# A change to a kernel

A Trainium2 kernel in raw Bass. Each change is traced through the code before it is run; then its result is given, and at the end why.

## The inputs

From the reference program:

~~~python
kernel_name = 'mk_gnn_resnorm_d2_gnn_r32_5c9825'
~~~

The reference program's inputs, by name, type and shape:

~~~text
x: float32 [96, 1024]
src: int32 [3168]
dst: int32 [3168]
edge_type_5: int32 [3168]
L0_gnn_edge_type_weights: float32 [4]
L0_gnn_wq: float32 [1024, 1024]
L0_gnn_bq: float32 [1024]
L0_gnn_wk: float32 [1024, 1024]
L0_gnn_bk: float32 [1024]
L0_gnn_wv: float32 [1024, 1024]
L0_gnn_bv: float32 [1024]
L0_gnn_wiq: float32 [1024, 1024]
L0_gnn_biq: float32 [1024]
L0_gnn_wik: float32 [1024, 1024]
L0_gnn_bik: float32 [1024]
L0_gnn_wiv: float32 [1024, 1024]
L0_gnn_biv: float32 [1024]
L0_gnn_wo: float32 [1024, 1024]
L0_gnn_bo: float32 [1024]
L1_gnn_W: float32 [1024, 1024]
L1_gnn_a: float32 [1, 2048]
~~~

## The kernel

This version passes the check below. Parts that the changes do not touch are left out, as marked.

~~~python
import concourse.bass as bass
from concourse import mybir
from contextlib import ExitStack
def build(nc, x, src, dst, edge_type_5, etw, wq, bq, wk, bk, wv, bv, wiq, biq, wik, bik, wiv, biv, wo, bo,
          gat_w, gat_a, out):
    f32, bf16, i32 = mybir.dt.float32, mybir.dt.bfloat16, mybir.dt.int32
    ALU, ACT, AX = mybir.AluOpType, mybir.ActivationFunctionType, mybir.AxisListType
    N, F = x.shape
    P = 128
    KC = F // P
    HEADS, HD = 16, F // 16
    HALF = F // 2
    SCALE = HD ** -0.5
    E = src.shape[0]
    EP = P
    EC = (E + EP - 1) // EP
    FULL = E // EP
    EG = 4
    KEY_GROUPS = [(c, min(EG, EC - c)) for c in range(0, EC, EG)]
    DG = 5
# ... lines 21 to 28 stand in the diff
    TPM = F // TR
    NRAW, NWT = 6, 6
    STREAM = [wq, wk, wiq, wik, wv, wiv, wo]
# ... lines 32 to 44 stand in the diff
    ctx = ExitStack()
    with ctx:
        def sb(name, shape, dt=f32):
            return ctx.enter_context(nc.sbuf_tensor(name, shape, dt))
        def ps(name):
            return ctx.enter_context(nc.psum_tensor(name, [P, 512], f32))
        def sem(name):
# ... lines 52 to 58 stand in the diff
        qT = sb("qT", [P, KC, N])
        kT = sb("kT", [P, KC, N])
# ... lines 61 to 64 left out
        late = sb("late", [P, HEADS * N + 2 * F])
        probsT_all = late[:, 0:HEADS * N].rearrange("p (h n) -> p h n", h=HEADS)
# ... lines 67 to 78 stand in the diff
        biasT = sb("biasT", [P, NB * KC])
# ... lines 80 to 90 left out
        chunk_exp = sb("chunk_exp", [EP, EC], i32)
        chunk_scale_i = sb("chunk_scale_i", [EP, EC], i32)
# ... lines 93 to 101 left out
        absentT = sb("absentT", [N, N])
# ... lines 103 to 106 left out
        z_sum = sb("z_sum", [N, N])
        z_leaky = sb("z_leaky", [N, N])
# ... lines 109 to 124 stand in the diff
        v2 = v2_mixed[0:N, 0, :]
        mixed = v2_mixed[0:N, 1, :]
        x_band = scratch[0:N, :]
        junk = scratch
# ... lines 129 to 136 stand in the diff
        y2 = probs[:, :, :].rearrange("p h n -> p (h n)")[:, 0:F]
        final = probsT[:, :, :].rearrange("p h n -> p (h n)")[:, 0:F]
# ... lines 139 to 146 stand in the diff
        first_in = [[sem(f"first_in{tile}{j}") for j in range(2)] for tile in range(HALVED_LOADS)]
        gat_w_in = [sem(f"gat_w_in{g}") for g in range(4)]
        gat_a_in, out_done = sem("gat_a_in"), sem("out_done")
        gat_a_cols_ready, gat_a_spread = sem("gat_a_cols_ready"), sem("gat_a_spread")
        wt_ready, tile_done = sem("wt_ready"), sem("tile_done")
        acc_read, wide_read = sem("acc_read"), sem("wide_read")
# ... lines 153 to 161 left out
        keys_apart_ready, chunk_exp_ready, chunk_scale_ready = (
            sem("keys_apart_ready"), sem("chunk_exp_ready"), sem("chunk_scale_ready"))
        etw_pre, etw_ln, mask_ready = sem("etw_pre"), sem("etw_ln"), sem("mask_ready")
        scores_psum, masked_ready, probs_ready, probsT_psum, probsT_ready = (
            sem("scores_psum"), sem("masked_ready"), sem("probs_ready"), sem("probsT_psum"),
            sem("probsT_ready"))
        mix_psum, mixed_ready, oT_psum, oT_ready = (
# ... lines 169 to 193 stand in the diff
            return (head // 2) % 2
# ... lines 195 to 213 left out
        def load_bands(queue, tile, bands):
            m, slot, rows = matrix_of(tile), tile % NRAW, tile_rows(tile)
            if tile >= NRAW:
                queue.wait_ge(wt_ready, 2 * (tile - NRAW + 1))
            for a in bands:
                to = raw[32 * a:32 * a + 32, slot, :].rearrange("p (c i) -> p c i", c=8)
                if m == T_WIV:
                    for pair in range(2):
                        queue.dma_start(to[:, 4 * pair:4 * pair + 4, :],
                                        head_rows(tile, pair)[:, :, 256 * a:256 * a + 256]
                                        ).then_inc(raw_in[slot], 16)
                else:
                    queue.dma_start(to, rows[:, :, 256 * a:256 * a + 256]).then_inc(raw_in[slot], 16)
# ... lines 227 to 232 left out
        def load_gat_w(queue, g, bands):
            gw = gat_w.rearrange("(a k b) n -> a b k n", a=4, k=KC)
# ... lines 235 to 244 stand in the diff
            sp.dma_start(x_nodes[0:N // 2, :], x[0:N // 2, :]).then_inc(x_in, 16)
            for tile in range(HALVED_LOADS):
# ... lines 247 to 253 stand in the diff
                sp.dma_start(out[:, cols], final[:, cols]).then_inc(out_done, 16)
            sp.wait_ge(out_done, 32)
        @block.gpsimd
        def _(pool):
            links = [0]
            def link(ins):
                links[0] += 1
                ins.then_inc(pool_chain, 1)
                pool.wait_ge(pool_chain, links[0])
# ... lines 263 to 268 stand in the diff
            for m, b in ((4, biq), (5, bik)):
# ... lines 270 to 285 left out
            pool.dma_start(edge_rows_i[LOW + FULL:LOW + EC, 0, 0:E - FULL * EP], dst[FULL * EP:E].rearrange(
# ... lines 287 to 297 stand in the diff
            link(nc.gpsimd.tensor_copy(own_place[LOW:2 * LOW, :], ident[LOW:2 * LOW, LOW:2 * LOW]))
            link(nc.gpsimd.tensor_copy(own_weight[LOW:2 * LOW, :], ident[LOW:2 * LOW, LOW:2 * LOW]))
# ... lines 300 to 332 left out
            link(nc.gpsimd.tensor_tensor(edge_work[:, 4, :], edge_work[:, 4, :], edge_work[:, 3, :], ALU.mult))
            pool.wait_ge(dst_hot_ready, EC // DG)
# ... lines 335 to 355 stand in the diff
        @block.scalar
        def _(act):
            links = [0]
            def link(ins):
                links[0] += 1
                ins.then_inc(act_chain, 1)
                act.wait_ge(act_chain, links[0])
# ... lines 363 to 367 left out
            for g in range(2):
                act.wait_ge(xT_psum, g + 1)
                nc.scalar.activation(xT[:, 4 * g:4 * g + 4, :], misc[g][:, 0:4 * N].rearrange(
# ... lines 371 to 378 stand in the diff
            dest = {T_WQ: (qT, 0), T_WK: (kT, 1), T_WIQ: (q2T, 4), T_WIK: (k2T, 5), T_WV: (vT, 2)}
            def evacuate(tile, turn):
                act.wait_ge(tile_done, tile + 1)
# ... lines 382 to 388 left out
                last.then_inc(acc_read, 1)
            def exps(b):
                act.wait_ge(masked_ready, BANK_ORDER.index(b) + 1)
                for hh in HEADS_OF[b]:
# ... lines 393 to 404 stand in the diff
                                                bias=edge_cols[:, 1, DG * g + j:DG * g + j + 1])
                link(last)
                ins = nc.scalar.activation(dst_hot[:, DG * g:DG * g + DG, :], apart[:, :, :], ACT.Relu, scale=-1.0, bias=1.0)
                ins.then_inc(dst_hot_ready, 1)
# ... lines 409 to 414 left out
            def evacuate_v2(half):
                act.wait_ge(tile_done, T_WIV + 2 * half + 2)
                nc.scalar.activation(v2[:, half * HALF:(half + 1) * HALF], wide[half][0:N, :], ACT.Copy
                                     ).then_inc(wide_read, 1)
            for tile in range(T_WIV):
                evacuate(tile, tile)
                if tile == 2:
                    act.wait_ge(edge_psum, 1)
                    nc.scalar.activation(edge_cols[:, :, :], misc[3][0:EP, 0:4 * EC].rearrange(
# ... lines 424 to 431 stand in the diff
                for g in DST_GROUPS.get(tile, ()):
                    place_dst(g)
                if tile == 12:
# ... lines 435 to 464 stand in the diff
                nc.scalar.activation(elu_e[:, cols], z_banks[piece][0:N, 0:width(piece)], ACT.Exp, scale=col(INV)
# ... lines 466 to 482 stand in the diff
        @block.vector
        def _(dve):
            links = [0]
            def link(ins):
                links[0] += 1
                ins.then_inc(dve_chain, 1)
                dve.wait_ge(dve_chain, links[0])
# ... lines 490 to 527 left out
            def build_mask():
# ... lines 529 to 533 left out
                for w in range(4):
                    link(nc.vector.tensor_scalar(weight_term[:, :], mask_part[:, :], float(w),
                                                 etw_soft[:, w:w + 1], ALU.is_equal, ALU.mult))
                    ins = nc.vector.tensor_tensor(mask[:, :], mask[:, :], weight_term[:, :], ALU.add)
                    if w < 3:
                        link(ins)
                    else:
# ... lines 541 to 547 stand in the diff
                for hh in HEADS_OF[b]:
                    s = slot_of(hh)
                    last = nc.vector.scalar_tensor_tensor(
                        out=probs[:, hh, :], in0=misc[b][0:N, s * N:(s + 1) * N], scalar=SCALE,
                        in1=mask[:, :], op0=ALU.mult, op1=ALU.add)
                link(last)
                heads = probs[:, HEADS_OF[b][0]:HEADS_OF[b][-1] + 1:4, :]
                nc.vector.tensor_reduce(col(NMAX + 4 * b, 4), heads, AX.X, ALU.max, negate=True
                                        ).then_inc(masked_ready, 1)
            def statistics(parts):
# ... lines 558 to 563 left out
                nc.vector.tensor_scalar(col(VEPS), col(AGG + 1), EPS, None, ALU.add).then_inc(var_ready, 1)
            dve.wait_ge(x_in, 32)
# ... lines 566 to 582 stand in the diff
                heads = acc[g][0:N, :].rearrange("p (a e f d) -> p e a f d", a=4, e=2, f=2)
                inv = col(ROWINV + 8 * g, 8).rearrange("p (a e f d) -> p e a f d", a=4, e=2, f=1)
                for e in range(2):
                    nc.vector.tensor_tensor(to[:, e], heads[:, e], inv[:, e].to_broadcast([N, 4, 2, 32]),
                                            ALU.mult).then_inc(mixed_ready, 1)
            def evacuate_oT(g):
                dve.wait_ge(oT_psum, g + 1)
                nc.vector.tensor_tensor(
# ... lines 591 to 604 stand in the diff
                link(nc.vector.reciprocal(col(ROWINV + 8 * g, 8), col(ROWSUM + 8 * g, 8)))
            for tile in range(1, TILES):
                transpose_tile(tile)
                if tile == 2:
                    dve.wait_ge(etw_in, 16)
                    nc.vector.scalar_tensor_tensor(out=etw_a[:, :], in0=etw_all[:, :], scalar=-1.0,
# ... lines 611 to 626 stand in the diff
                if 6 <= tile < 10:
                    for g in range(2 * (tile - 6), min(2 * (tile - 6) + 2, len(KEY_GROUPS))):
                        compare_keys(g)
                if tile == EDGES_AT + 3:
                    read_edges()
# ... lines 632 to 688 stand in the diff
                    dve.wait_ge(elu_done, 2 * piece + 1)
                    link(nc.vector.scalar_tensor_tensor(out=y2[:, cols], in0=elu_e[:, cols], scalar=1.0,
                                                        in1=x1[:, cols], op0=ALU.min, op1=ALU.add))
                    dve.wait_ge(elu_done, 2 * piece + 2)
                    link(nc.vector.scalar_tensor_tensor(out=y2[:, cols], in0=elu_r[:, cols], scalar=-1.0,
# ... lines 694 to 700 stand in the diff
                span = OUT_PARTS[half]
                nc.vector.tensor_scalar(final[:, span], y2[:, span], col(AGG), col(RSTD), ALU.subtract,
                                        ALU.mult).then_inc(final_ready, 1)
        @block.tensor
        def _(pe):
# ... lines 706 to 709 left out
            for k in range(KC):
                last = nc.tensor.transpose(misc[k // 4][:, (k % 4) * N:(k % 4 + 1) * N],
                                           x_band[:, k * P:(k + 1) * P], ident[0:N, 0:N])
                if k % 4 == 3:
                    last.then_inc(xT_psum, 1)
            for _ in range(WARM_UP[1]):
                nc.tensor.matmul(misc[3][:, 0:P], ident[:, :], ident[:, :], start=True, stop=True)
            def transpose_biases():
                pe.wait_ge(bias_in, 16 * 7)
                nc.tensor.transpose(misc[2][:, 0:NB * KC], bias_rows[:, :], ident[0:NB * KC, 0:NB * KC]
# ... lines 720 to 726 stand in the diff
                                               ident[0:EC, 0:EC])
                last = nc.tensor.matmul(misc[3][0:EP, 3 * EC:4 * EC], keys_bf[:, :], own_weight[:, 0:EC],
                                        start=True, stop=True)
                last.then_inc(edge_psum, 1)
            def column_products(tile, rhs):
                turn = tile
                m, slot = matrix_of(tile), tile % NWT
                if turn >= 2:
                    pe.wait_ge(acc_read, turn - 1)
                for j in range(2):
                    pe.wait_ge(wt_ready, 2 * tile + j + 1)
                    for k in range(KC):
                        if tile == 1 and j == 0 and k == KC // 2:
# ... lines 740 to 748 stand in the diff
                pe.wait_ge(wt_ready, 2 * tile + 2)
# ... lines 750 to 767 left out
            for tile in range(T_WIV):
# ... lines 769 to 783 left out
                if tile == EDGES_AT:
# ... lines 785 to 793 left out
                    last.then_inc(edges_psum, 1)
# ... lines 795 to 801 stand in the diff
                        for slot in range(4):
# ... lines 803 to 820 left out
            def transpose_mixed(g):
# ... lines 822 to 826 left out
                last.then_inc(oT_psum, 1)
            def project(t, g, js):
# ... lines 829 to 843 stand in the diff
                    for hh in HEADS_OF[b]:
                        pe.wait_ge(probs_ready, HEAD_ORDER.index(hh) + 1)
                        last = nc.tensor.transpose(misc[b][0:N, slot_of(hh) * N:(slot_of(hh) + 1) * N],
                                                   probs[:, hh, :], ident[0:N, 0:N])
                    last.then_inc(probsT_psum, 1)
# ... lines 849 to 866 left out
            project(3, 0, (0,))
# ... lines 868 to 938 stand in the diff
def kernel(**inputs):
# ... lines 940 to 953 left out
~~~

## The check

Each version is built for the chip and then run in the instruction-level simulator with its race detector on. The run must end, and the outputs must be finite and agree with the reference within bounds. A version can fail by a data race, a semaphore race, a deadlock, NaN or inf, wrong values, a read of memory that it has not written, or a refusal by the build. The simulator fills memory that was never written with NaN and refuses most reads of bytes that still belong to an earlier tile.

## Change 1, to the kernel above

~~~diff
--- before.py
+++ after.py
@@ -21,8 +21,7 @@
     LOW = 32
     EXP0, EXP_STEP, MANTISSA = 78, 4, 23
     WARM_UP = (8, 4)
-    POOL_TURNS = 14
-    POOL_SIDES = [(k, side) for k in range(6) for side in range(2)] + [(6, 1), (7, 1)]
+    PE_COLS = 64
     NEG = -1.0e30
     EPS = 1e-5
     TR = 256
@@ -32,13 +31,12 @@
     TILES = TPM * len(STREAM)
     T_WQ, T_WK, T_WIQ, T_WIK, T_WV, T_WIV, T_WO = [TPM * m for m in range(7)]
     BANDED_OUT = (T_WQ, T_WK, T_WV, T_WO)
-    GAT_W_AFTER = (14, 15, 16, 17)
     BANK_ORDER = (0, 2, 1, 3)
     DST_GROUPS = {3: (0,), 4: (1,), 5: (2,), 6: (3,), 7: (4,)}
     EDGES_AT = 12
     HALVED_LOADS = 3
-    LOADS_AT = {0: (6,), 1: (7,), 2: (8,), 3: (9, 10), 4: (11,), 5: (12,), 6: (13,), 7: (14,), 9: (15,), 10: (16,),
-                12: (17,), 13: (18,), 14: (19,), 15: (20,), 16: (21, 22), 17: (23,), 18: (24,)}
+    SCORES_AT = 16
+    LEAD = 5
     EVEN_BANDS, ODD_BANDS = (0, 1), (2, 3)
     def matrix_of(tile):
         return tile - tile % TPM
@@ -52,7 +50,7 @@
             return ctx.enter_context(nc.semaphore(name))
         raw = sb("raw", [P, NRAW, KC * TR])
         wt = sb("wt", [P, NWT, KC * TR])
-        gat_w_sb = sb("gat_w_sb", [P, KC, 2 + F])
+        w_cols = sb("w_cols", [P, KC, F])
         x_nodes = sb("x_nodes", [N, F])
         scratch = sb("scratch", [P, F])
         xT = sb("xT", [P, KC, N])
@@ -67,12 +65,9 @@
         v2_mixed = late[:, HEADS * N:].rearrange("p (a n) -> p a n", a=2)
         gat_a_all = sb("gat_a_all", [P, 2, F])
         NA = 2 * F // 32
-        wsum = sb("wsum", [P, 3 * P])
-        wa_sum = sb("wa_sum", [P, 2])
-        wa_prod = sb("wa_prod", [P, 2, F])
+        edge_room = sb("edge_room", [P, 2 * F])
         ones = sb("ones", [P, N])
-        mean_rows = sb("mean_rows", [P, N])
-        logit_parts = sb("logit_parts", [N, 4])
+        mean_weight = sb("mean_weight", [P, P])
         ident = sb("ident", [P, P])
         NB = 7
         bias_rows = sb("bias_rows", [NB * KC, P])
@@ -109,16 +104,14 @@
         z_masked = sb("z_masked", [N, N])
         z_exp = sb("z_exp", [N, N])
         attention = sb("attention", [N, N])
-        gat_a_rows = wa_prod[0:NA, 1, F - P:F].rearrange("p (a r) -> p a r", a=4)
+        gat_a_rows = edge_room[0:NA, 2 * F - P:2 * F].rearrange("p (a r) -> p a r", a=4)
         gat_a_cols = small[:, 160:160 + NA]
-        wa = gat_w_sb[:, :, 0:2]
-        w_cols = gat_w_sb[:, :, 2:2 + F]
         src_hot = probs_all[:, :, :].rearrange("p h n -> p (h n)").bitcast(bf16)[:, 0:EC * N].rearrange(
             "p (c n) -> p c n", c=EC)
         dst_pair = late[:, :].bitcast(bf16)[:, 0:EC * 2 * N].rearrange("p (c s n) -> p c s n", c=EC, s=2)
         dst_val = dst_pair[:, :, 0, :]
         dst_hot = dst_pair[:, :, 1, :]
-        keys_apart = wa_prod[:, :, :].rearrange("p a n -> p (a n)").bitcast(bf16)[0:2 * LOW, 0:EC * EP].rearrange(
+        keys_apart = edge_room[:, :].bitcast(bf16)[0:2 * LOW, 0:EC * EP].rearrange(
             "p (c e) -> p c e", c=EC)
         probs = probs_all[0:N, :, :]
         probsT = probsT_all[0:N, :, :]
@@ -129,8 +122,7 @@
         oT = qT
         yT = vT
         x1 = x_nodes
-        x1_banded = scratch[0:N, :]
-        sumsT = kT
+        ycT = kT
         h = v2
         elu_e = mixed
         elu_r = gat_a_all[0:N, 0, :]
@@ -139,8 +131,12 @@
         acc = [ps(f"acc{i}") for i in range(2)]
         wide = [ps(f"wide{i}") for i in range(2)]
         misc = [ps(f"misc{i}") for i in range(4)]
-        z_banks = (wide[0], wide[1], misc[3], misc[2])
-        sums_banks = (misc[0], misc[3])
+        wo_places = ((misc[2], 0), (misc[2], 2 * N), (misc[3], 0), (acc[0], 0))
+        mean_bank = misc[2]
+        h_banks = (misc[0], misc[1], acc[1], acc[0])
+        logit_bank = misc[3]
+        z_banks = (wide[0], wide[1], misc[2], misc[0])
+        degree_bank = acc[1]
         raw_in = [sem(f"raw_in{i}") for i in range(NRAW)]
         x_in, bias_in = sem("x_in"), sem("bias_in")
         edge_in, edge_low_in, etw_in = sem("edge_in"), sem("edge_low_in"), sem("etw_in")
@@ -169,25 +165,20 @@
             sem("mix_psum"), sem("mixed_ready"), sem("oT_psum"), sem("oT_ready"))
         yT_ready, y_psum, var_ready, x1_ready = (
             sem("yT_ready"), sem("y_psum"), sem("var_ready"), sem("x1_ready"))
-        wsum_ready, wa_ready, wa_sum_ready, neg_mean_ready, mean_psum, mean_rows_ready, rstd_ready = (
-            sem("wsum_ready"), sem("wa_ready"), sem("wa_sum_ready"), sem("neg_mean_ready"),
-            sem("mean_psum"), sem("mean_rows_ready"), sem("rstd_ready"))
-        h_psum, h_ready, dots_psum, logits_ready, spread_psum, gexp_in, gexp_out, adj_ready = (
-            sem("h_psum"), sem("h_ready"), sem("dots_psum"), sem("logits_ready"), sem("spread_psum"),
-            sem("gexp_in"), sem("gexp_out"), sem("adj_ready"))
-        wa_prod_ready, wa_dve_ready = sem("wa_prod_ready"), sem("wa_dve_ready")
-        agg_psum, degree_psum, x1_back = sem("agg_psum"), sem("degree_psum"), sem("x1_back")
-        sums_psum, sums_ready = sem("sums_psum"), sem("sums_ready")
+        mean_psum, centred_ready, rstd_ready = sem("mean_psum"), sem("centred_ready"), sem("rstd_ready")
+        h_psum, h_ready, dots_ready, logits_psum, gexp_in, gexp_out, adj_ready = (
+            sem("h_psum"), sem("h_ready"), sem("dots_ready"), sem("logits_psum"), sem("gexp_in"),
+            sem("gexp_out"), sem("adj_ready"))
+        agg_psum, degree_psum = sem("agg_psum"), sem("degree_psum")
         inv_ready, elu_done, final_ready = sem("inv_ready"), sem("elu_done"), sem("final_ready")
         pool_chain, dve_chain, act_chain = sem("pool_chain"), sem("dve_chain"), sem("act_chain")
-        AGG, VEPS, RSTD, NEGM, MHALF, STAT = 0, 2, 3, 4, 5, 96
-        ROWSUM, ROWINV, NMAX, DOTS, AL, INV = 32, 48, 64, 80, 84, 86
+        AGG, VEPS, RSTD, MHALF, STAT = 0, 2, 3, 5, 96
+        ROWSUM, ROWINV, NMAX, DOTS, INV = 32, 48, 64, 80, 88
         def col(c, w=1, p=N):
             return small[0:p, c:c + w]
         PIECES = (slice(0, 3 * P), slice(3 * P, 5 * P), slice(5 * P, 7 * P), slice(7 * P, F))
         OUT_PARTS = (slice(0, 5 * P), slice(5 * P, F))
-        SPLIT = TR - 2
-        PARTS = (slice(0, SPLIT), slice(SPLIT, PIECES[0].stop))
+        W_QUARTERS = (2, 3, 4, 4)
         def width(piece):
             return PIECES[piece].stop - PIECES[piece].start
         def half_of(head):
@@ -235,10 +226,6 @@
             cols = slice(TR * g, TR * g + TR)
             for a in bands:
                 queue.dma_start(w_cols[32 * a:32 * a + 32, :, cols], gw[a, :, :, cols]).then_inc(gat_w_in[g], 16)
-        def load(queue, tile, bands):
-            load_bands(queue, tile, bands)
-            if tile in GAT_W_AFTER:
-                load_gat_w(queue, GAT_W_AFTER.index(tile), bands)
         block = ctx.enter_context(nc.Block())
         @block.sync
         def _(sp):
@@ -247,7 +234,9 @@
                 for j in range(2):
                     load_half(sp, tile, j, EVEN_BANDS)
             for tile in range(HALVED_LOADS, TILES):
-                load(sp, tile, EVEN_BANDS)
+                load_bands(sp, tile, EVEN_BANDS)
+            for g in range(4):
+                load_gat_w(sp, g, EVEN_BANDS)
             for half in range(2):
                 sp.wait_ge(final_ready, half + 1)
                 cols = OUT_PARTS[half]
@@ -263,6 +252,8 @@
             link(nc.gpsimd.memset(ident[:, :], 0.0))
             nc.gpsimd.affine_select(out=ident[:, :], in_=ident[:, :], compare_op=ALU.not_equal, fill=1.0,
                                     base=0, pattern=[[-1, P]], channel_multiplier=1).then_inc(ident_ready, 1)
+            nc.gpsimd.iota(chunk_exp[:, :], pattern=[[EXP_STEP, EC]], base=EXP0, channel_multiplier=0
+                           ).then_inc(chunk_exp_ready, 1)
             for m, b in enumerate((bq, bk, bv, bo)):
                 pool.dma_start(bias_rows[KC * m:KC * m + KC, :].rearrange("k (a d) -> k a d", a=4),
                                b.rearrange("(a k d) -> k a d", a=4, k=KC)).then_inc(bias_in, 16)
@@ -287,11 +278,10 @@
                 "(c e) -> c e", c=1)).then_inc(edge_low_in, 16)
             link(nc.gpsimd.memset(later[:, :], 1.0))
             link(nc.gpsimd.memset(ones[:, :], 1.0))
+            link(nc.gpsimd.memset(mean_weight[:, :], 1.0 / F))
             link(nc.gpsimd.memset(small[:, MHALF:MHALF + 1], -0.5))
             link(nc.gpsimd.memset(spread_weight[0:LOW, :], float(N)))
             link(nc.gpsimd.memset(spread_weight[LOW:2 * LOW, :], 1.0))
-            nc.gpsimd.iota(chunk_exp[:, :], pattern=[[EXP_STEP, EC]], base=EXP0, channel_multiplier=0).then_inc(chunk_exp_ready, 1)
-            pool.wait_ge(chunk_exp_ready, 1)
             link(nc.gpsimd.iota(node_ids[:, :], pattern=[[1, N]], base=0, channel_multiplier=0,
                                 allow_small_or_imprecise_dtypes=True))
             link(nc.gpsimd.tensor_copy(own_place[0:LOW, :], ident[0:LOW, 0:LOW]))
@@ -335,21 +325,6 @@
             nc.gpsimd.tensor_tensor(dst_val, dst_hot,
                                     edge_work[:, 4, :].rearrange("p (c n) -> p c n", n=1)
                                     .to_broadcast([EP, EC, N]), ALU.mult).then_inc(val_ready, 1)
-            pool.wait_ge(gat_a_spread, 2)
-            for g in range(4):
-                pool.wait_ge(gat_w_in[g], 64)
-            for turn, (k, side) in enumerate(POOL_SIDES):
-                if turn >= 2:
-                    pool.wait_ge(wa_ready, turn - 1)
-                nc.gpsimd.tensor_tensor(wa_prod[:, turn % 2, :], w_cols[:, k, :], gat_a_all[:, side, :], ALU.mult
-                                        ).then_inc(wa_prod_ready, 1)
-            link(nc.gpsimd.tensor_tensor(wsum[:, :], w_cols[:, 0, 0:3 * P], w_cols[:, 1, 0:3 * P], ALU.add))
-            for k in range(2, KC):
-                ins = nc.gpsimd.tensor_tensor(wsum[:, :], wsum[:, :], w_cols[:, k, 0:3 * P], ALU.add)
-                if k < KC - 1:
-                    link(ins)
-                else:
-                    ins.then_inc(wsum_ready, 1)
             for turn in range(2):
                 pool.wait_ge(var_ready, turn + 1)
                 nc.gpsimd.tensor_tensor(col(RSTD), col(VEPS), col(MHALF), ALU.pow).then_inc(rstd_ready, 1)
@@ -371,8 +346,8 @@
                     "p (c n) -> p c n", c=4), ACT.Copy).then_inc(xT_ready, 1)
             for j in range(2):
                 load_half(act, 2, j, ODD_BANDS)
-            for tile in range(3, NRAW):
-                load(act, tile, ODD_BANDS)
+            for tile in range(3, 5):
+                load_bands(act, tile, ODD_BANDS)
             act.wait_ge(bias_psum, 1)
             nc.scalar.activation(biasT[:, :], misc[2][:, 0:NB * KC], ACT.Copy).then_inc(bias_ready, 1)
             act.wait_ge(bias_ready, 1)
@@ -393,12 +368,6 @@
                     nc.scalar.activation(probs[:, hh, :], probs[:, hh, :], ACT.Exp,
                                          bias=col(NMAX + 4 * b + slot_of(hh)),
                                          accum_out=col(ROWSUM + place_of(hh))).then_inc(probs_ready, 1)
-            def add_up(turns):
-                for turn in turns:
-                    k, side = POOL_SIDES[turn]
-                    act.wait_ge(wa_prod_ready, turn + 1)
-                    nc.scalar.activation(wa_prod[:, turn % 2, :], wa_prod[:, turn % 2, :], ACT.Copy,
-                                         accum_out=wa[:, k, side:side + 1]).then_inc(wa_ready, 1)
             def place_dst(g):
                 for j in range(DG):
                     last = nc.scalar.activation(apart[:, j, :], node_ids[:, :], ACT.Square, scale=-1.0,
@@ -424,8 +393,7 @@
                         "p (k c) -> p k c", k=4), ACT.Copy).then_inc(edge_cols_ready, 1)
                     nc.scalar.activation(gat_a_cols[:, :], misc[3][:, P:P + NA], ACT.Copy
                                          ).then_inc(gat_a_cols_ready, 1)
-                for later_tile in LOADS_AT.get(tile, ()):
-                    load(act, later_tile, ODD_BANDS)
+                load_bands(act, tile + LEAD, ODD_BANDS)
                 if tile == 3:
                     act.wait_ge(edge_cols_ready, 1)
                     act.wait_ge(pool_const, 1)
@@ -435,30 +403,17 @@
                     act.wait_ge(etw_pre, 1)
                     link(nc.scalar.activation(etw_a[:, :], etw_a[:, :], ACT.Exp))
                     nc.scalar.activation(etw_a[:, :], etw_a[:, :], ACT.Ln, bias=1.0).then_inc(etw_ln, 1)
-                if tile == 17:
-                    add_up((0,))
-                if tile == 18:
-                    exps(0)
-                    add_up((1,))
-            exps(2)
-            load(act, T_WO + 1, ODD_BANDS)
-            add_up((2,))
-            exps(1)
-            add_up((3,))
-            exps(3)
-            load(act, T_WO + 2, ODD_BANDS)
-            add_up((4,))
+            for i, b in enumerate(BANK_ORDER):
+                exps(b)
+                if i > 0:
+                    load_bands(act, T_WO + i, ODD_BANDS)
+            evacuate_v2(0)
             evacuate_probsT((0, 2))
-            evacuate_v2(0)
-            load(act, T_WO + 3, ODD_BANDS)
-            add_up((5, 6, 7))
+            load_gat_w(act, 0, ODD_BANDS)
             evacuate_probsT((1, 3))
-            add_up((8,))
             evacuate_v2(1)
-            add_up(range(9, POOL_TURNS))
-            act.wait_ge(mean_psum, 1)
-            nc.scalar.activation(mean_rows[:, :], misc[1][:, 0:N], ACT.Copy).then_inc(mean_rows_ready, 1)
-            act.wait_ge(rstd_ready, 1)
+            for g in range(1, 4):
+                load_gat_w(act, g, ODD_BANDS)
             def elu_parts(piece):
                 act.wait_ge(agg_psum, piece + 1)
                 cols = PIECES[piece]
@@ -466,17 +421,13 @@
                                      ).then_inc(elu_done, 1)
                 nc.scalar.activation(elu_r[:, cols], z_banks[piece][0:N, 0:width(piece)], ACT.Relu, scale=col(INV)
                                      ).then_inc(elu_done, 1)
+            act.wait_ge(rstd_ready, 1)
+            for piece, cols in enumerate(PIECES):
+                act.wait_ge(h_psum, piece + 1)
+                nc.scalar.activation(h[:, cols], h_banks[piece][0:N, 0:width(piece)], ACT.Copy,
+                                     scale=col(RSTD)).then_inc(h_ready, 1)
             act.wait_ge(gexp_in, 1)
-            nc.scalar.activation(z_exp[:, :], z_masked[:, :], ACT.Exp).then_inc(gexp_out, 1)
-            for part, cols in enumerate(PARTS):
-                act.wait_ge(h_psum, part + 1)
-                at = 2 if part == 0 else 0
-                nc.scalar.activation(h[:, cols], acc[part][0:N, at:at + cols.stop - cols.start], ACT.Copy,
-                                     scale=col(RSTD)).then_inc(h_ready, 1)
-            for half in range(2):
-                act.wait_ge(sums_psum, half + 1)
-                nc.scalar.activation(sumsT[:, 4 * half:4 * half + 4, :], sums_banks[half][:, 0:4 * N].rearrange(
-                    "p (c n) -> p c n", c=4), ACT.Copy).then_inc(sums_ready, 1)
+            nc.scalar.activation(z_exp[:, :], z_leaky[:, :], ACT.Exp, scale=-1.0).then_inc(gexp_out, 1)
             act.wait_ge(inv_ready, 1)
             for piece in range(len(PIECES)):
                 elu_parts(piece)
@@ -541,7 +492,7 @@
                         ins.then_inc(mask_ready, 1)
             def read_count():
                 dve.wait_ge(countT_psum, 1)
-                nc.vector.tensor_scalar(absentT[:, :], wide[1][0:N, 0:N], 0.5, NEG, ALU.is_lt, ALU.mult)
+                nc.vector.tensor_scalar(absentT[:, :], wide[1][0:N, 0:N], 0.5, -NEG, ALU.is_lt, ALU.mult)
                 nc.vector.tensor_copy(countT[:, :], wide[1][0:N, 0:N]).then_inc(count_ready, 1)
             def mask_scores(b):
                 dve.wait_ge(scores_psum, BANK_ORDER.index(b) + 1)
@@ -566,17 +517,10 @@
             nc.vector.tensor_copy(x_band[:, :].rearrange("p (k a d) -> p a k d", k=KC, a=4),
                                   x_nodes[:, :].rearrange("p (a k d) -> p a k d", k=KC, a=4)
                                   ).then_inc(x_band_ready, 1)
+            dve.wait_ge(chunk_exp_ready, 1)
+            nc.vector.tensor_single_scalar(chunk_scale_i[:, :], chunk_exp[:, :], MANTISSA,
+                                           op=ALU.logical_shift_left).then_inc(chunk_scale_ready, 1)
             transpose_tile(0)
-            def products_with_a(ks):
-                dve.wait_ge(gat_a_spread, 2)
-                for g in range(4):
-                    dve.wait_ge(gat_w_in[g], 64)
-                for i, k in enumerate(ks):
-                    if i:
-                        dve.wait_ge(wa_dve_ready, i)
-                    nc.vector.scalar_tensor_tensor(
-                        out=junk[:, :], in0=w_cols[:, k, :], scalar=1.0, in1=gat_a_all[:, 0, :],
-                        op0=ALU.mult, op1=ALU.mult, accum_out=wa[:, k, 0:1]).then_inc(wa_dve_ready, 1)
             def divide_mix(g):
                 dve.wait_ge(mix_psum, g + 1)
                 to = mixed[:, g * HALF:(g + 1) * HALF].rearrange("p (e f a d) -> p e a f d", e=2, f=2, a=4)
@@ -591,14 +535,19 @@
                     oT[:, 4 * g:4 * g + 4, :], misc[g][:, 0:4 * N].rearrange("p (c n) -> p c n", c=4),
                     biasT[:, 6 * KC + 4 * g:6 * KC + 4 * g + 4].rearrange("p (c n) -> p c n", n=1)
                     .to_broadcast([P, 4, N]), ALU.add).then_inc(oT_ready, 1)
-            def residual_1(b):
-                dve.wait_ge(tile_done, T_WO + 2 * b + 2)
-                for i in range(4):
-                    chunk = 4 * (i % 2) + 2 * b + i // 2
+            def residual_1(t):
+                dve.wait_ge(tile_done, T_WO + t + 1)
+                bank, at = wo_places[t]
+                for j in range(2):
+                    chunk = 4 * j + t
                     nc.vector.scalar_tensor_tensor(
-                        out=yT[:, chunk, :], in0=misc[2 + b][:, i * N:(i + 1) * N],
+                        out=yT[:, chunk, :], in0=bank[:, at + j * N:at + (j + 1) * N],
                         scalar=biasT[:, 3 * KC + chunk:3 * KC + chunk + 1], in1=xT[:, chunk, :],
                         op0=ALU.add, op1=ALU.add).then_inc(yT_ready, 1)
+            def centre(half):
+                nc.vector.tensor_tensor(ycT[:, 4 * half:4 * half + 4, :], yT[:, 4 * half:4 * half + 4, :],
+                                        mean_bank[:, 0:N].rearrange("p (c n) -> p c n", c=1).to_broadcast([P, 4, N]),
+                                        ALU.subtract).then_inc(centred_ready, 1)
             def invert_rowsums(g):
                 for b in (g, g + 2):
                     dve.wait_ge(probs_ready, 4 * BANK_ORDER.index(b) + 4)
@@ -611,16 +560,6 @@
                                                    in1=etw_all[:, :], op0=ALU.mult, op1=ALU.min
                                                    ).then_inc(etw_pre, 1)
                     dve.wait_ge(xT_ready, 2)
-                    dve.wait_ge(chunk_exp_ready, 1)
-                    nc.vector.tensor_single_scalar(chunk_scale_i[:, :], chunk_exp[:, :], MANTISSA,
-                                                   op=ALU.logical_shift_left).then_inc(chunk_scale_ready, 1)
-                if tile in (13, 14):
-                    side = tile - 13
-                    dve.wait_ge(gat_a_cols_ready, 1)
-                    nc.vector.transpose(gat_a_all[:, side, :].rearrange("p (m r) -> p m r", r=32),
-                                        gat_a_cols[:, side * NA // 2:(side + 1) * NA // 2].rearrange(
-                                            "p (m r) -> p m r", r=1).to_broadcast([P, NA // 2, 32])
-                                        ).then_inc(gat_a_spread, 1)
                 if tile == 6:
                     dve.wait_ge(edge_cols_ready, 1)
                     dve.wait_ge(pool_const, 1)
@@ -632,57 +571,54 @@
                     build_mask()
                 if tile == EDGES_AT + 5:
                     read_count()
-                if tile == 18:
+                if tile == SCORES_AT + 1:
                     dve.wait_ge(mask_ready, 1)
-                if 18 <= tile < 22:
-                    mask_scores(BANK_ORDER[tile - 18])
+                if SCORES_AT < tile <= SCORES_AT + 4:
+                    mask_scores(BANK_ORDER[tile - SCORES_AT - 1])
                 if tile == 24:
                     invert_rowsums(0)
                 if tile == 25:
                     invert_rowsums(1)
                     divide_mix(0)
                     evacuate_oT(0)
+            for side in range(2):
+                dve.wait_ge(gat_a_cols_ready, 1)
+                nc.vector.transpose(gat_a_all[:, side, :].rearrange("p (m r) -> p m r", r=32),
+                                    gat_a_cols[:, side * NA // 2:(side + 1) * NA // 2].rearrange(
+                                        "p (m r) -> p m r", r=1).to_broadcast([P, NA // 2, 32])
+                                    ).then_inc(gat_a_spread, 1)
             divide_mix(1)
-            products_with_a((6, 7))
             evacuate_oT(1)
-            residual_1(0)
-            residual_1(1)
-            dve.wait_ge(wa_ready, POOL_TURNS)
-            dve.wait_ge(wa_dve_ready, 2 * KC - POOL_TURNS)
-            nc.vector.tensor_reduce(wa_sum[:, :], wa.rearrange("p k a -> p a k"), AX.X, ALU.add
-                                    ).then_inc(wa_sum_ready, 1)
+            for t in range(TPM):
+                residual_1(t)
+            dve.wait_ge(yT_ready, 2 * TPM)
+            dve.wait_ge(mean_psum, 1)
+            for half in range(2):
+                centre(half)
             dve.wait_ge(y_psum, 2)
             statistics(wide[half][0:N, :] for half in range(2))
-            nc.vector.tensor_scalar(col(NEGM), col(AGG), -1.0, None, ALU.mult).then_inc(neg_mean_ready, 1)
-            dve.wait_ge(dots_psum, 1)
-            nc.vector.tensor_copy(logit_parts[:, 0:2], misc[0][0:N, 0:2])
-            link(nc.vector.tensor_copy(logit_parts[:, 2:4], acc[0][0:N, 0:2]))
-            dve.wait_ge(neg_mean_ready, 1)
-            link(nc.vector.scalar_tensor_tensor(out=col(DOTS, 2), in0=logit_parts[:, 0:2], scalar=col(NEGM),
-                                                in1=logit_parts[:, 2:4], op0=ALU.mult, op1=ALU.add))
             dve.wait_ge(rstd_ready, 1)
-            nc.vector.tensor_scalar(col(AL, 2), col(DOTS, 2), col(RSTD), None, ALU.mult
-                                    ).then_inc(logits_ready, 1)
-            def normalise(half):
-                nc.vector.tensor_scalar(x1_banded[:, half * HALF:(half + 1) * HALF], wide[half][0:N, :],
-                                        col(AGG), col(RSTD), ALU.subtract, ALU.mult).then_inc(x1_ready, 1)
-            normalise(0)
-            dve.wait_ge(logits_ready, 1)
-            dve.wait_ge(spread_psum, 1)
-            link(nc.vector.tensor_scalar(z_sum[:, :], misc[2][0:N, 0:N], col(AL + 1), None, ALU.add))
-            link(nc.vector.scalar_tensor_tensor(out=z_leaky[:, :], in0=z_sum[:, :], scalar=0.1,
-                                                in1=z_sum[:, :], op0=ALU.mult, op1=ALU.max))
-            nc.vector.scalar_tensor_tensor(out=z_masked[:, :], in0=z_leaky[:, :], scalar=-1.0, in1=absentT[:, :],
-                                           op0=ALU.mult, op1=ALU.add).then_inc(gexp_in, 1)
+            for half in range(2):
+                nc.vector.tensor_scalar(
+                    x1[:, :].rearrange("p (a k d) -> p k a d", a=4, k=KC)[:, 4 * half:4 * half + 4],
+                    wide[half][0:N, :].rearrange("p (k a d) -> p k a d", k=4, a=4),
+                    col(AGG), col(RSTD), ALU.subtract, ALU.mult).then_inc(x1_ready, 1)
+            dve.wait_ge(gat_a_spread, 2)
+            for piece, cols in enumerate(PIECES):
+                dve.wait_ge(h_ready, piece + 1)
+                for side in range(2):
+                    if piece or side:
+                        dve.wait_ge(dots_ready, 2 * piece + side)
+                    nc.vector.scalar_tensor_tensor(
+                        out=junk[0:N, 0:width(piece)], in0=h[:, cols], scalar=1.0, in1=gat_a_all[0:N, side, cols],
+                        op0=ALU.mult, op1=ALU.mult, accum_out=col(DOTS + 2 * piece + side)).then_inc(dots_ready, 1)
+            dve.wait_ge(logits_psum, 1)
+            nc.vector.scalar_tensor_tensor(out=z_leaky[:, :], in0=logit_bank[0:N, 0:N], scalar=0.1,
+                                           in1=logit_bank[0:N, 0:N], op0=ALU.mult, op1=ALU.max).then_inc(gexp_in, 1)
             dve.wait_ge(gexp_out, 1)
             nc.vector.tensor_tensor(attention[:, :], z_exp[:, :], countT[:, :], ALU.mult).then_inc(adj_ready, 1)
-            normalise(1)
-            dve.wait_ge(x1_ready, 2)
-            nc.vector.tensor_copy(x1[:, :].rearrange("p (a k d) -> p k a d", a=4, k=KC),
-                                  x1_banded[:, :].rearrange("p (k a d) -> p k a d", k=KC, a=4)
-                                  ).then_inc(x1_back, 1)
             dve.wait_ge(degree_psum, 1)
-            link(nc.vector.tensor_scalar(col(INV + 1), misc[1][0:N, 0:1], EPS, None, ALU.add))
+            link(nc.vector.tensor_scalar(col(INV + 1), degree_bank[0:N, 0:1], EPS, None, ALU.add))
             nc.vector.reciprocal(col(INV), col(INV + 1)).then_inc(inv_ready, 1)
             def residual_2():
                 for piece, cols in enumerate(PIECES):
@@ -694,7 +630,7 @@
                                                         in1=y2[:, cols], op0=ALU.add, op1=ALU.add))
                     for c in range(cols.start, cols.stop, P):
                         yield y2[:, c:c + P]
-            dve.wait_ge(x1_back, 1)
+            dve.wait_ge(x1_ready, 2)
             statistics(residual_2())
             dve.wait_ge(rstd_ready, 2)
             for half in range(2):
@@ -720,7 +656,7 @@
                                     ).then_inc(bias_psum, 1)
             def transpose_edges():
                 pe.wait_ge(gat_a_in, 16)
-                nc.tensor.transpose(misc[3][:, P:P + NA], wa_prod[0:NA, 1, F - P:F], ident[0:NA, 0:NA])
+                nc.tensor.transpose(misc[3][:, P:P + NA], edge_room[0:NA, 2 * F - P:2 * F], ident[0:NA, 0:NA])
                 pe.wait_ge(edge_conv, 1)
                 for k in range(3):
                     last = nc.tensor.transpose(misc[3][0:EP, k * EC:(k + 1) * EC], edge_rows[0:EC, k, :],
@@ -740,9 +676,11 @@
                             transpose_biases()
                         if tile == 0 and j == 0 and k % 4 == 0:
                             pe.wait_ge(xT_ready, k // 4 + 1)
-                        last = nc.tensor.matmul(acc[turn % 2][:, j * N:(j + 1) * N],
-                                                wt[:, slot, k * TR + j * P:k * TR + (j + 1) * P],
-                                                rhs[:, k, :], start=(k == 0), stop=(k == KC - 1))
+                        for c in range(0, P, PE_COLS):
+                            at = k * TR + j * P + c
+                            last = nc.tensor.matmul(acc[turn % 2][c:c + PE_COLS, j * N:(j + 1) * N],
+                                                    wt[:, slot, at:at + PE_COLS], rhs[:, k, :],
+                                                    start=(k == 0), stop=(k == KC - 1))
                 last.then_inc(tile_done, 1)
             def row_products(tile, part):
                 slot, t = tile % NWT, tile % TPM
@@ -795,7 +733,7 @@
                 if tile == EDGES_AT + 2:
                     pe.wait_ge(count_copied, 1)
                     nc.tensor.transpose(wide[1][0:N, 0:N], count[:, :], ident[0:N, 0:N]).then_inc(countT_psum, 1)
-                if tile == 17:
+                if tile == SCORES_AT:
                     pe.wait_ge(acc_read, T_WV)
                     pe.wait_ge(keys_compared, len(KEY_GROUPS))
                     for even, odd in (BANK_ORDER[0:2], BANK_ORDER[2:4]):
@@ -829,15 +767,16 @@
                 tile = T_WO + t
                 if g == 0:
                     pe.wait_ge(wt_ready, 2 * tile + 2)
+                bank, at = wo_places[t]
                 for j in js:
-                    i = 2 * (t % 2) + j
                     for k in range(4 * g, 4 * g + 4):
-                        at = k * TR + j * P
-                        last = nc.tensor.matmul(misc[2 + t // 2][:, i * N:(i + 1) * N],
-                                                wt[:, tile % NWT, at:at + P], oT[:, k, :],
-                                                start=(i == 0 and k == 0), stop=(k == KC - 1),
-                                                skip_group_check=True)
-                if g == 1:
+                        for c in range(0, P, PE_COLS):
+                            w = k * TR + j * P + c
+                            last = nc.tensor.matmul(bank[c:c + PE_COLS, at + j * N:at + (j + 1) * N],
+                                                    wt[:, tile % NWT, w:w + PE_COLS], oT[:, k, :],
+                                                    start=(at == 0 and j == 0 and k == 0), stop=(k == KC - 1),
+                                                    skip_group_check=True)
+                if g == 1 and js[-1] == 1:
                     last.then_inc(tile_done, 1)
             def transpose_probs(banks):
                 for b in banks:
@@ -868,71 +807,58 @@
             transpose_mixed(1)
             project(3, 0, (1,))
             pe.wait_ge(oT_ready, 2)
-            for t in range(TPM):
+            def add_mean(ts):
+                for t in ts:
+                    pe.wait_ge(yT_ready, 2 * t + 2)
+                    for j in range(2):
+                        last = nc.tensor.matmul(mean_bank[:, 0:N], mean_weight[:, :], yT[:, 4 * j + t, :],
+                                                start=(t == 0 and j == 0), stop=(t == TPM - 1 and j == 1))
+                if ts[-1] == TPM - 1:
+                    last.then_inc(mean_psum, 1)
+            def transpose_y(ts):
+                for t in ts:
+                    for j in range(2):
+                        last = nc.tensor.transpose(wide[j][0:N, t * P:(t + 1) * P], yT[:, 4 * j + t, :], ident[:, :])
+                        if t == TPM - 1:
+                            last.then_inc(y_psum, 1)
+            for t in range(3):
                 project(t, 1, (0, 1))
-            def graph_products(part, ks):
-                cols = slice(0, TR) if part == 0 else slice(TR, 2 + PIECES[0].stop)
-                for k in ks:
-                    last = nc.tensor.matmul(acc[part][0:N, 0:cols.stop - cols.start], yT[:, k, :],
-                                            gat_w_sb[:, k, cols], start=(k == 0), stop=(k == KC - 1))
-                return last
-            def subtract_mean(part):
-                at = 2 if part == 0 else 0
-                cols = PARTS[part]
-                nc.tensor.matmul(acc[part][0:N, at:at + cols.stop - cols.start], mean_rows[:, :],
-                                 wsum[:, cols], start=False, stop=True, skip_group_check=True
-                                 ).then_inc(h_psum, 1)
-            def sum_neighbours(half):
-                pe.wait_ge(x1_ready, half + 1)
-                for k in range(4):
-                    c = (4 * half + k) * P
-                    last = nc.tensor.matmul(sums_banks[half][:, k * N:(k + 1) * N], x1_banded[:, c:c + P],
-                                            attention[:, :], start=True, stop=True)
-                last.then_inc(sums_psum, 1)
-            def summed_products(piece):
+            project(3, 1, (0,))
+            add_mean((0, 1))
+            project(3, 1, (1,))
+            add_mean((2,))
+            transpose_y((0, 1))
+            add_mean((3,))
+            transpose_y((2, 3))
+            nc.tensor.matmul(logit_bank[0:N, 0:N], ident[0:N, 0:N], absentT[:, :], start=True, stop=False)
+            def add_logits(piece):
+                pe.wait_ge(dots_ready, 2 * piece + 1)
+                nc.tensor.matmul(logit_bank[0:N, 0:N], col(DOTS + 2 * piece).to_broadcast([N, N]), ident[0:N, 0:N],
+                                 start=False, stop=False)
+                pe.wait_ge(dots_ready, 2 * piece + 2)
+                return nc.tensor.matmul(logit_bank[0:N, 0:N], ident[0:N, 0:N],
+                                        col(DOTS + 2 * piece + 1).to_broadcast([N, N]),
+                                        start=False, stop=(piece == len(PIECES) - 1))
+            for piece, cols in enumerate(PIECES):
+                for g in range(W_QUARTERS[piece - 1] if piece else 0, W_QUARTERS[piece]):
+                    pe.wait_ge(gat_w_in[g], 64)
                 for k in range(KC):
-                    if piece == 1 and k % 4 == 0:
-                        pe.wait_ge(sums_ready, k // 4 + 1)
-                    last = nc.tensor.matmul(z_banks[piece][0:N, 0:width(piece)], sumsT[:, k, :],
-                                            w_cols[:, k, PIECES[piece]], start=(k == 0), stop=(k == KC - 1))
-                last.then_inc(agg_psum, 1)
-            for g in range(4):
-                pe.wait_ge(gat_w_in[g], 64)
-            pe.wait_ge(yT_ready, 4)
-            pe.wait_ge(wa_ready, POOL_TURNS)
-            pe.wait_ge(wa_dve_ready, 2 * KC - POOL_TURNS)
-            graph_products(0, (0, 4, 1, 5))
-            pe.wait_ge(yT_ready, 8)
-            for k in range(KC):
-                last = nc.tensor.transpose(wide[k // 4][0:N, (k % 4) * P:(k % 4 + 1) * P], yT[:, k, :],
-                                           ident[:, :])
-                if k % 4 == 3:
-                    last.then_inc(y_psum, 1)
-            pe.wait_ge(wa_sum_ready, 1)
-            nc.tensor.matmul(misc[0][0:N, 0:2], ones[:, :], wa_sum[:, :], start=True, stop=True)
-            graph_products(0, (2, 6, 3, 7)).then_inc(dots_psum, 1)
-            graph_products(1, (0, 4, 1, 5, 2))
-            pe.wait_ge(logits_ready, 1)
-            nc.tensor.matmul(misc[2][0:N, 0:N], col(AL).to_broadcast([N, N]), ident[0:N, 0:N],
-                             start=True, stop=True).then_inc(spread_psum, 1)
-            pe.wait_ge(neg_mean_ready, 1)
-            nc.tensor.matmul(misc[1][:, 0:N], col(NEGM).to_broadcast([N, P]), ident[0:N, 0:N],
-                             start=True, stop=True).then_inc(mean_psum, 1)
-            graph_products(1, (6, 3, 7))
-            pe.wait_ge(mean_rows_ready, 1)
-            pe.wait_ge(wsum_ready, 1)
-            subtract_mean(0)
-            subtract_mean(1)
+                    if piece == 0 and k % 4 == 0:
+                        pe.wait_ge(centred_ready, k // 4 + 1)
+                    last = nc.tensor.matmul(h_banks[piece][0:N, 0:width(piece)], ycT[:, k, :], w_cols[:, k, cols],
+                                            start=(k == 0), stop=(k == KC - 1))
+                last.then_inc(h_psum, 1)
+                if piece >= 2:
+                    add_logits(piece - 2)
+            add_logits(2)
+            add_logits(3).then_inc(logits_psum, 1)
             pe.wait_ge(adj_ready, 1)
-            nc.tensor.matmul(misc[1][0:N, 0:1], attention[:, :], ones[0:N, 0:1], start=True, stop=True
+            pe.wait_ge(x1_ready, 2)
+            nc.tensor.matmul(degree_bank[0:N, 0:1], attention[:, :], ones[0:N, 0:1], start=True, stop=True
                              ).then_inc(degree_psum, 1)
-            sum_neighbours(0)
-            sum_neighbours(1)
-            pe.wait_ge(h_ready, 2)
-            nc.tensor.matmul(wide[0][0:N, 0:width(0)], attention[:, :], h[:, PIECES[0]],
-                             start=True, stop=True).then_inc(agg_psum, 1)
-            for piece in (1, 2, 3):
-                summed_products(piece)
+            for piece, cols in enumerate(PIECES):
+                nc.tensor.matmul(z_banks[piece][0:N, 0:width(piece)], attention[:, :], h[:, cols],
+                                 start=True, stop=True).then_inc(agg_psum, 1)
 _INS = ['x', 'src', 'dst', 'edge_type_5', 'L0_gnn_edge_type_weights', 'L0_gnn_wq', 'L0_gnn_bq', 'L0_gnn_wk',
         'L0_gnn_bk', 'L0_gnn_wv', 'L0_gnn_bv', 'L0_gnn_wiq', 'L0_gnn_biq', 'L0_gnn_wik', 'L0_gnn_bik',
         'L0_gnn_wiv', 'L0_gnn_biv', 'L0_gnn_wo', 'L0_gnn_bo', 'L1_gnn_W', 'L1_gnn_a']
~~~

### Trace

1. The diff in order:
 - Constants: `POOL_TURNS`, `GAT_W_AFTER` and `LOADS_AT` go. `PE_COLS = 64`, `SCORES_AT = 16` and `LEAD = 5` come.
 - SBUF: `gat_w_sb` becomes `w_cols`, `wa_prod` becomes `edge_room` of the same size, `mean_weight` is new, and `ycT` aliases `kT`.
 - PSUM: `wo_places` puts output tiles 0 and 1 in misc[2], tile 2 in misc[3] and tile 3 in acc[0]. `mean_bank` is misc[2], `logit_bank` is misc[3], and `h_banks`, `z_banks` and `degree_bank` are reassigned.
 - Semaphores: the wsum/wa/sums families go; `centred_ready`, `dots_ready` and `logits_psum` come.
 - Queues: sp loads `gat_w` last. Pool loses its products. ACT loads tile + 5 and writes h in four pieces. DVE runs `residual_1` per tile, centres, and makes the dots. PE uses 64-column matmuls, a mean matmul and a logit accumulation.

2. Loads on ACT: tiles 3 and 4 come first, then `load_bands(act, tile + LEAD, ...)` for tile 0..19 gives 5..24, and `T_WO + i` gives 25, 26, 27. Together with the halved loads of 0..2, all 28 tiles are covered. Load 6 waits `wt_ready` 2; load 24 waits 38; load 27 waits 44, which DVE gives at tile 21, after its mask work at tiles 17..20. `T_WIV` is 20, so the exps follow that loop. No cycle shows in the printed lines; the PE order around v2 is left out.

3. The 64-column split: `acc[turn % 2][c:c + PE_COLS, ...]` with c = 0 and 64 writes quadrants 0–1 and 2–3. Do the two starts erase each other? The Trainium skill's PSUM page states that `first_mm` clears the bank on the quadrants written only, so the halves are independent. The j = 1 start comes after j = 0 has finished accumulating.

4. `project` starts only where `at == 0 and j == 0 and k == 0`. Tile 0 clears misc[2] for both halves c; tile 1 at 2N finds clear bits and overwrites. Tile 2 clears misc[3] and tile 3 clears acc[0]; their j = 1 columns then overwrite once. The sums come out right.

5. Who reads misc[2], and when? `residual_1(0)` waits only `dve.wait_ge(tile_done, T_WO + t + 1)`, which is 25, then reads `bank[:, at + j * N:at + (j + 1) * N]`: misc[2], columns 0..2N, all 128 partitions. On PE, `for t in range(3): project(t, 1, (0, 1))` raises `tile_done` to 25 at the end of t = 0 and goes straight on to t = 1. With g = 1 that call has no wait. It writes misc[2], columns 2N..4N, in c = 0..64 and 64..128.

6. Does any line order that write against the read? PE's first wait on DVE after this is `pe.wait_ge(yT_ready, 2 * t + 2)` in `add_mean`, which follows project(1), project(2) and project(3, 1, (0,)). None stands before project(1, 1). The columns are disjoint but the bank and all quadrants are the same. The PSUM page says a TensorE write and a VectorE read on one bank × quadrant collide even at disjoint columns, and that the hardware does not arbitrate. The removed `residual_1(b)` waited `T_WO + 2 * b + 2`, after both tiles of its bank; the per-tile version drops that protection.

7. A second place of the same kind: `add_mean((0, 1))` at t = 0 waits `yT_ready` 2, which covers `residual_1(0)`, and writes `mean_bank[:, 0:N]` in misc[2]. `residual_1(1)` may then still be reading misc[2] columns 2N..4N; its increments 3 and 4 are awaited only before the t = 1 mean matmuls. This pair is also unordered.

8. Other banks. misc[3] for the logits: the `absentT` matmul follows `add_mean((3,))`, which waits `yT_ready` 8, so `residual_1(2)` is finished. acc[0] for h piece 3 is free by the same wait. misc[2] for z piece 2: `centred_ready` 2 has closed the mean reads. acc[1] for the degree and misc[0] for z piece 3: `adj_ready` follows all dots, hence all `h_ready`. wide[0] and wide[1] for z: `pe.wait_ge(x1_ready, 2)` closes them.

9. Logit arithmetic: `absentT` is now +1e30 where no edge exists, and exp with `scale=-1.0` gives 0 there. `col(DOTS + 2 * piece)` broadcast as the stationary operand gives side 0 along the free axis, and the other matmul gives side 1 along partitions, matching the old spread. The columns 80..87 do not reach INV at 88.

10. Operands: `z_leaky` uses `in0=logit_bank[0:N, 0:N]` and `in1=logit_bank[0:N, 0:N]`. The PSUM page allows a VectorE instruction only one tensor input from PSUM; a second reads as zeros without an error. On the chip that would turn the leaky term into max(0.1z, 0), so negative logits lose their slope. This is a second fault: wrong values, or a refusal if the builder tests it. No printed line shows such a test.

11. New reads and their writers: `mean_weight` is memset on Pool early; `chunk_scale_i` follows `chunk_exp_ready`; `gat_a_all` is written by DVE and awaited with `gat_a_spread` 2; each w_cols piece waits enough quarters (2, 3, 4, 4 of 256 columns cover 384, 640, 896, 1024). `elu_r` over `gat_a_all` comes after `inv_ready`, past the dots.

12. Ranking: the unordered pair of steps 5 and 6 exists on every schedule and precedes the logits. The double PSUM operand would come first only as a build refusal, which nothing printed shows. The forecast is a PSUM bank conflict on misc[2] between `project(1, 1)` and `residual_1(0)`.

Verdict before the run: it fails with a data race (chance of passing: 21 in 100).

### Result

The version was refused by the build.

~~~text
AssertionError: scalar_tensor_tensor: in0 and in1 cannot both be in PSUM; an instruction reads at most one non-scalar input from PSUM (copy one to SBUF first)
  line 877, in kernel: build(nc, *args, out)
  line 434, in build: @block.vector
  line 616, in _: nc.vector.scalar_tensor_tensor(out=z_leaky[:, :], in0=logit_bank[0:N, 0:N], scalar=0.1,
~~~

## Trying a fix

Step 10 found this fault. The refusal at line 616 names its `scalar_tensor_tensor` into `z_leaky`, whose `in0` and `in1` are both `logit_bank`. A repair can place the logits in SBUF first; `z_sum` is free. No other printed instruction has two PSUM inputs.

~~~diff
--- before.py
+++ after.py
@@ -614,6 +614,7 @@
                         op0=ALU.mult, op1=ALU.mult, accum_out=col(DOTS + 2 * piece + side)).then_inc(dots_ready, 1)
             dve.wait_ge(logits_psum, 1)
-            nc.vector.scalar_tensor_tensor(out=z_leaky[:, :], in0=logit_bank[0:N, 0:N], scalar=0.1,
-                                           in1=logit_bank[0:N, 0:N], op0=ALU.mult, op1=ALU.max).then_inc(gexp_in, 1)
+            link(nc.vector.tensor_copy(z_sum[:, :], logit_bank[0:N, 0:N]))
+            nc.vector.scalar_tensor_tensor(out=z_leaky[:, :], in0=z_sum[:, :], scalar=0.1,
+                                           in1=z_sum[:, :], op0=ALU.mult, op1=ALU.max).then_inc(gexp_in, 1)
             dve.wait_ge(gexp_out, 1)
             nc.vector.tensor_tensor(attention[:, :], z_exp[:, :], countT[:, :], ALU.mult).then_inc(adj_ready, 1)
~~~

The copy reads PSUM once, `link` orders it before the leaky step, and that step then reads only `z_sum`, so the refusal should go. No space is added and no semaphore count that another engine awaits changes. The refusal came before any run, so the unordered misc[2] accesses of steps 5 to 7 are untested; if the race detector works by bank, they show next. That is the main risk. Chance of passing: 57 in 100.

The patched version failed with a data race.

~~~text
PsumBankConflict: PSUM bank conflict (core 0): DVE READ(misc2) and the earlier PE WRITE(misc2) both use PSUM bank 6, partitions 0-31, and nothing orders them: the earlier instruction is PE instruction #879 and engine DVE is only synchronized with PE instructions through #868. Two engines may not access one 2048-byte PSUM bank within the same 32-partition quadrant at the same time, reads included and whether or not their bytes overlap (here partitions 0-63 on PE and 0-127 on DVE): the bank is one single-ported RAM per partition and the hardware does not arbitrate. On trn2 the NEFF runs to completion and NRT reports TRAINIUM_NC_ERROR_TYPE_PSUM_COLLISION (NRT_EXEC_COMPLETED_WITH_ERR, code 1004), a colliding read can return corrupted data and a colliding Activation or DVE write is mostly dropped; measured for every pairing of a PE write, an Activation read or write and a DVE read or write in one block, clean across quadrants and across banks. Order the two with a semaphore wait, or put them on different banks. (neuron-cc's scheduler fences such pairs, in a pass concourse does not run; Ti
~~~

### A second try, on top of the first

The first fault is gone: the build passes, and the race of steps 5 and 6, which the refusal hid, now shows. DVE READ(misc2) meets PE instruction #879 on bank 6; DVE is synchronized only through #868. `residual_1(0)` waits `T_WO + t + 1`, so `project(1, 1)` may still write misc[2]. Its first half of 64 columns covers partitions 0-63, as the message gives. The per-tile wait of change 1 set this off. The message is cut after "Ti". Step 7 is the mirror: `add_mean` at t = 0 awaits two `yT_ready` counts while `residual_1(1)` reads misc[2]. A repair must finish both tiles before the first read, and all four reads before the first mean matmul. Two larger counts do this and keep the bank plan.

~~~diff
--- before.py
+++ after.py
@@ -537,5 +537,5 @@
                     .to_broadcast([P, 4, N]), ALU.add).then_inc(oT_ready, 1)
             def residual_1(t):
-                dve.wait_ge(tile_done, T_WO + t + 1)
+                dve.wait_ge(tile_done, T_WO + max(t, 1) + 1)
                 bank, at = wo_places[t]
                 for j in range(2):
@@ -811,5 +811,5 @@
             def add_mean(ts):
                 for t in ts:
-                    pe.wait_ge(yT_ready, 2 * t + 2)
+                    pe.wait_ge(yT_ready, 2 * max(t, 1) + 2)
                     for j in range(2):
                         last = nc.tensor.matmul(mean_bank[:, 0:N], mean_weight[:, :], yT[:, 4 * j + t, :],
~~~

DVE now reads misc[2] only after output tile 1, and PE returns to it only after both residuals. No cycle arises: PE runs all three projections and half the fourth before `add_mean`, with no DVE wait among them, and t = 1 already waited for 4. Tiles 2 and 3 have banks of their own. The later banks of step 8 look ordered. The remaining risk is the unrun tail: centring, dots, logits and values. Chance of passing: 77 in 100.

The patched version passed the check.

The passing run found no further fault behind the bank conflict; the patched version was not run on a chip. The patch cures both faults. It gives up `residual_1(0)` beside `project(1, 1)` and the first mean matmul beside `residual_1(1)`, and adds a DVE copy; per-tile residuals and the centred mean stay. No run tested the `yT_ready` hunk alone, so its need rests on the printed waits. The second try's "must" is too wide: the message also names different banks as a repair.

## Why change 1 failed

The deciding rule is the VectorE limit of one tensor input from PSUM, given by the Trainium skill's PSUM page and asserted while `build` emits the instruction, before any simulation. Before the change, `z_sum` was formed in SBUF first and served as both inputs.

The second fault's rule is one engine at a time per bank × quadrant. There the old wait, `T_WO + 2 * b + 2`, let DVE read only after both tiles of a bank.

On a chip. The build refuses this version, so no program exists and nothing reaches a chip.

The trace in hindsight. Step 12 went wrong. Step 10 had quoted the exact instruction and the one-PSUM-input rule, but step 12 ranked it second, for want of a printed test. That treated a hardware operand rule as unlikely to be tested by the build, though the check lists a refusal by the build among the ways to fail. The illegality holds on every schedule, and a refusal precedes any simulated race.

Steps 5 and 6 hold: once the refusal was mended, the run reported their misc[2] conflict. Step 7's pair was never reported by itself; the printed waits support it, and the patched version orders it.

To carry over. When a change points a two-input VectorE instruction at a PSUM bank, count its tensor inputs in PSUM. Two break a documented operand rule, and a refusal by the build comes before any race the simulator could report. Then order any two accesses by different engines to one bank × 32-partition quadrant, even at disjoint columns, or put them in different banks or quadrants.
